# A change to a kernel

A Trainium2 kernel in raw Bass. Each change is traced through the code before it is run; then its result is given, and at the end why.

## The inputs

From the reference program:

~~~python
kernel_name = 'mk_decoder_preln_d2_seqx_r8_51af06'
~~~

The reference program's inputs, by name, type and shape:

~~~text
x: float32 [32, 128, 128]
ctx_1024: float32 [32, 128, 128]
itok_S_0_31: int32 [128]
L0_attn_W_DQ: float32 [64, 8]
L0_attn_W_UQ: float32 [8, 64]
L0_attn_W_DKV: float32 [128, 8]
L0_attn_W_UKV: float32 [16, 128]
L0_attn_W_QR: float32 [64, 8]
L0_attn_W_KR: float32 [64, 8]
L0_attn_W_O: float32 [8, 8]
L0_attn_q_norm_w: float32 [8]
L0_attn_k_norm_w: float32 [8]
L0_xattn_Wq: float32 [128, 128]
L0_xattn_Wkv: float32 [128, 16]
L0_xattn_Wc: float32 [128, 128]
L0_ffn_wf: float32 [128, 128]
L0_ffn_uf: float32 [128, 128]
L0_ffn_bf: float32 [128]
L0_ffn_wi: float32 [128, 128]
L0_ffn_ui: float32 [128, 128]
L0_ffn_bi: float32 [128]
L0_ffn_wc: float32 [128, 128]
L0_ffn_uc: float32 [128, 128]
L0_ffn_bc: float32 [128]
L0_ffn_wo: float32 [128, 128]
L0_ffn_uo: float32 [128, 128]
L0_ffn_bo: float32 [128]
L0_ffn_in_c: float32 [128]
L1_attn_Wq: float32 [128, 128]
L1_attn_bq: float32 [128]
L1_attn_Wk: float32 [128, 128]
L1_attn_bk: float32 [128]
L1_attn_Wv: float32 [128, 128]
L1_attn_bv: float32 [128]
L1_attn_Wp: float32 [128, 128]
L1_attn_bp: float32 [128]
L1_attn_Wo: float32 [128, 128]
L1_attn_bo: float32 [128]
L1_attn_u: float32 [1, 16, 1, 8]
L1_attn_v: float32 [1, 16, 1, 8]
L1_ffn_w_gate: float32 [16, 128]
L1_ffn_w1_e: float32 [16, 64, 128]
L1_ffn_w3_e: float32 [16, 64, 128]
L1_ffn_w2_e: float32 [16, 128, 64]
L1_ffn_w1_s: float32 [128, 128]
L1_ffn_w3_s: float32 [128, 128]
L1_ffn_w2_s: float32 [128, 128]
~~~

## The kernel

This version passes the check below. Parts that the changes do not touch are left out, as marked.

~~~python
from contextlib import ExitStack
import concourse.bass as bass
from concourse import mybir
F32 = mybir.dt.float32
BF16 = mybir.dt.bfloat16
I32 = mybir.dt.int32
ALU = mybir.AluOpType
ACT = mybir.ActivationFunctionType
AX = mybir.AxisListType
NB, S, D = 32, 128, 128
H, HD = 16, 8
R, PT = 4, 4
# ... lines 13 to 26 left out
EX, FW = 16, 64
TILES = EX * FW // 128 + 1
class Phase:
    pass
def wait(eng, sem, count):
    if isinstance(count, int) and count <= 0:
        return
    eng.wait_ge(sem, count)
# ... lines 35 to 64 left out
def decoder(nc, t, out):
    with ExitStack() as ctx:
# ... lines 67 to 75 left out
        psum = ctx.enter_context(nc.psum_tensor("psum", [128, 8, 512], F32))
        bank = [psum[:, i, :] for i in range(8)]
        quads = [b.rearrange("s (p k) -> s p k", p=PT) for b in bank]
# ... lines 79 to 152 left out
        w_o1 = sb("w_o1", [D, D])
        bias_rows = sb("bias_rows", [S, 7, D])
        bias_q = sb("bias_q", [S, 2, D])
        Q, K = 1, 2
        shift_row = sb("shift_row", [S, D])
        posT = sb("posT", [128, H // 2, S], BF16)
        pos_rows = sb("pos_rows", [S, 2, H, S + 1])
        pos_score = sb("pos_score", [S, 2, H, S])
        summed = sb("summed", [S, 2, PT, S])
        topmost = sb("topmost", [S, 2, PT])
        skew = [nc.dram_tensor(f"skew{i}", (H, S * (S + 1)), F32, kind="Internal").ap() for i in range(2)]
        stats4 = sb("stats4", [S, 4, 6])
        meanvar4 = sb("meanvar4", [S, 2, 4, 2])
        meanvar8 = sb("meanvar8", [S, NB // 4, 4, 2])
        vareps4 = sb("vareps4", [S, NB])
        rstd4 = sb("rstd4", [S, NB])
        xn4 = sb("xn4", [S, 4, D])
        itok = sb("itok", [1, S], I32)
        yT = sb("yT", [D, NB, S])
        y_chunk = [hidden[:, 0, :, :], hidden[:, 1, :, :]] + [
            kT[:, i, :, :].rearrange("k t s -> k (t s)").bitcast(F32).rearrange("k (c o) -> k c o", c=4) for i in range(2)]
        projected = yT[:, 0:16, :].rearrange("s (a w) (h d) -> s a w h d", a=4, h=H)
        causalT4 = yT[:, 16:18, :].rearrange("s a k -> s (a k)").bitcast(BF16).rearrange("s (p k) -> s p k", p=PT)
        keysT = seqT[:, 0:16, :].rearrange("k a s -> k (a s)").bitcast(BF16).rearrange("k (a t s) -> k a t s", a=4, t=H // 2)
        shiftedT = seqT[:, 16:24, :].rearrange("k a s -> k (a s)").bitcast(BF16).rearrange("k (a t s) -> k a t s", a=2, t=H // 2)
        w_gate = sb("w_gate", [D, EX])
        w_up1 = sb("w_up1", [D, TILES, 128])
        w_up3 = sb("w_up3", [D, TILES, 128])
        w_down = sb("w_down", [128, TILES, D])
        xT = summed[:, :, :, :]
        scores4 = sb("scores4", [S, 4, EX])
        top = sb("top", [S, 4, 4, 2, 2])
        pair_hi, pair_lo = top[:, :, :, 0, :], top[:, :, :, 1, :]
        best = sb("best", [S, 2, 4, 4])
        group_score = sb("group_score", [S, 4, 4])
        group_gt = sb("group_gt", [S, 4, 4, 4])
        group_eq = sb("group_eq", [S, 4, 4, 4])
        group_rank = sb("group_rank", [S, 4, 4])
        masked = sb("masked", [S, 4, 4, 4])
        scores_space = pos_score[:, :, :, :].rearrange("s a h k -> s (a h k)")
        expert_gt = scores_space[:, 0:1024].rearrange("s (k e f) -> s k e f", k=4, e=EX)
        expert_eq = scores_space[:, 1024:2048].rearrange("s (k e f) -> s k e f", k=4, e=EX)
        weight_rows = scores_space[:, 2048:4096].rearrange("m (a t) -> m a t", a=4)
        expert_rank = sb("expert_rank", [S, 4, EX])
        chosen = sb("chosen", [S, 4, EX])
        total = sb("total", [S, 4])
        combine = sb("combine", [S, 128])
# ... lines 200 to 207 stand in the diff
        k0 = Phase()
        [k0.zero, k0.ones, k0.half, k0.kvzero, k0.wqx, k0.cast, k0.qnws, k0.qkw, k0.fold, k0.carry, k0.mask] = sems(
            "k0", "zero ones half kvzero wqx cast qnws qkw fold carry mask")
        A = Phase()
        [A.proj, A.sq, A.ms, A.mse, A.rr, A.qn, A.qtop, A.kn1, A.kn2, A.kn, A.ktop, A.split, A.hs, A.v,
         A.qT_ps, A.qT, A.kT_ps, A.kT, A.s, A.mx, A.nm, A.again_ps, A.again, A.s2, A.p, A.o, A.on,
         A.x] = sems(
            "a", "proj sq ms mse rr qn qtop kn1 kn2 kn ktop split hs v qT_ps qT kT_ps kT s mx nm again_ps again s2 p o "
            "on x")
        norm = sems("norm", "stats aggr var rstd xn xnT_ps xnT")
        def share_norm(q, base):
            q.base = base
            q.stats, q.aggr, q.var, q.rstd, q.xn, q.xnT_ps, q.xnT = norm
        share_norm(A, 0)
        way_back = sems("back", "oT oT_ps rec")
        def share_back(q, first):
            q.first = first
            q.oT, q.oT_ps, q.rec = way_back
        share_back(A, 0)
        A.weights, A.out_free, A.attn_free = A.p, A.on, A.x
        A.max_bank, A.score_bank, A.out_bank = bank[0:2], bank[2:4], bank[4]
        A.ln_bank, A.proj_bank, A.head_bank, A.key_bank = bank[5], bank[5], bank[6], bank[7]
        A.again_bank = A.head_bank
        A.shared_v, A.stacked = None, True
        B = Phase()
        [B.proj, B.q, B.kv, B.split, B.ks, B.vT_ps, B.v, B.qT_ps, B.qT, B.s, B.mx, B.nm, B.again_ps, B.again,
         B.s2, B.s2b, B.p, B.pb, B.o, B.on, B.aT_ps, B.aT, B.y, B.x] = sems(
            "b", "proj q kv split ks vT_ps v qT_ps qT s mx nm again_ps again s2 s2b p pb o on aT_ps aT y "
            "x")
        share_norm(B, NB)
        share_back(B, NB)
        B.attn_free = B.aT_ps
        B.max_space = psum[:, 0:2, 0:2 * KEYS].rearrange("s b (h k) -> s b h k", h=2)
        B.score_bank, B.sum_bank, B.out_bank, B.ln_bank, B.head_bank = bank[2:4], bank[4], bank[5], bank[6], bank[7]
        B.attn_space, B.y_space = B.head_bank[:, 0:S], B.head_bank[:, S:S + D]
        B.stacked = True
        probs_sum = probs
        C = Phase()
        [C.g, C.g2, C.f, C.c, C.keep, C.fresh, C.cell, C.zero_cell, C.scaled, C.padded, C.z, C.h, C.hT_ps, C.x] = sems(
            "c", "g g2 f c keep fresh cell zero_cell scaled padded z h hT_ps x")
        share_norm(C, 2 * NB)
        C.ln_bank = bank[2]
        STEP_GROUPS = NB // 4
        C.two_bank, C.third_bank = bank[0:2], bank[3:5]
        C.h_bank, C.hT_bank = bank[0:2], bank[3:5]
        P = Phase()
        [P.proj, P.q, P.split, P.v, P.bias, P.qT_ps, P.qT, P.kT_ps, P.kT,
# ... lines 255 to 267 left out
        P.prob_bank, P.out_bank, P.ln_bank, P.pos_bank, P.head_bank = bank[2:4], bank[4], bank[5], bank[6], bank[7]
# ... lines 269 to 282 left out
        E.y_bank = bank[0:2]
# ... lines 284 to 339 left out
            eng.dma_start(matrix(chunk, j), t["ctx_1024"][:, at(layer), :].rearrange("d a o -> d (a o)")).then_inc(sem, 16)
        def stats_in_tail(dve, g):
            n = E.base + g
            wait(dve, P.x, 4 * g + 4)
            wait(dve, E.aggr, n)
            for k in range(4):
                last = dve.bn_stats(stats4[:, k, :], X[:, 4 * g + k, :])
            last.then_inc(E.stats, 1)
            wait(dve, E.stats, n + 1)
            wait(dve, E.var, n)
            dve.memset(carrier[0:1, :], 0.0)
            for k in range(4):
                last = dve.bn_aggr(meanvar8[:, g, k, :], stats4[:, k, :])
            last.then_inc(E.aggr, 1)
            wait(dve, E.aggr, n + 1)
            dve.tensor_scalar(vareps4[:, 4 * g:4 * g + 4].unsqueeze(2), meanvar8[:, g, :, 1:2], LN_EPS, None, ALU.add).then_inc(E.var, 1)
        def rstd_in_tail(pool, g):
            wait(pool, E.var, E.base + g + 1)
            pool.tensor_tensor(out=rstd4[:, 4 * g:4 * g + 4], in0=vareps4[:, 4 * g:4 * g + 4], in1=minus_half[:, 0:4], op=ALU.pow).then_inc(E.rstd, 1)
        def apply_in_tail(eng, g):
            wait(eng, E.rstd, E.base + g + 1)
            for k in range(4):
                last = eng.tensor_scalar(E.xn_spaces[g][:, k:k + 1, :], X[:, 4 * g + k:4 * g + k + 1, :], meanvar8[:, g, k, 0:1],
                                         rstd4[:, 4 * g + k:4 * g + k + 1], ALU.subtract, ALU.mult)
            last.then_inc(E.xn, 1)
        def turn_in_tail(pe, g):
            wait(pe, E.xn, E.base + g + 1)
            wait(pe, E.xnT, E.base + g - 1)
            for k in range(4):
                last = pe.transpose(E.ln_banks[g % 2][:, k * S:(k + 1) * S], E.xn_spaces[g][:, k, :], ident)
            last.then_inc(E.xnT_ps, 1)
        def save_in_tail(act, g):
            slot = in_group_slots(g)
            wait(act, E.xnT_ps, E.base + g + 1)
            if g >= NB // 8:
                wait(act, P.s, (NB - 3 + g - NB // 8) * R)
            act.activation(seqT[:, 4 * slot:4 * slot + 4, :], E.ln_banks[g % 2].rearrange("d (b s) -> d b s", b=4), ACT.Copy).then_inc(E.xnT, 1)
        def turn_group(pe, q, n):
            wait(pe, q.xn, q.base + n + 1)
            wait(pe, q.xnT, q.base + n)
            for k in range(4):
                last = pe.transpose(q.ln_bank[:, k * S:(k + 1) * S], xn4[:, k, :], ident)
            last.then_inc(q.xnT_ps, 1)
        F = Phase()
        [F.gate, F.scores, F.route, F.ties, F.cT_ps, F.cT, F.written, F.h1, F.h3, F.silu, F.gated, F.hid,
         F.y, F.x, F.zeroed] = sems(
            "f", "gate scores route ties cT_ps cT written h1 h3 silu gated hid y x zeroed")
# ... lines 387 to 398 stand in the diff
        [done.out] = sems("done", "out")
        block = ctx.enter_context(nc.Block())
        def ln_stats(dve, q, b, prev):
            prev = prev + q.base
            wait(dve, q.aggr, prev)
            dve.bn_stats(stats[:, :], X[:, at(b), :]).then_inc(q.stats, 1)
            wait(dve, q.stats, prev + 1)
            wait(dve, q.xn, prev)
            wait(dve, q.var, prev)
            dve.memset(carrier[0:1, :], 0.0)
            dve.bn_aggr(meanvar[:, :], stats[:, :]).then_inc(q.aggr, 1)
            wait(dve, q.aggr, prev + 1)
            wait(dve, q.rstd, prev)
            dve.tensor_scalar(vareps[:, :], meanvar[:, 1:2], LN_EPS, None, ALU.add).then_inc(q.var, 1)
        def turn_xn(pe, q, n, free, free_count):
            wait(pe, q.xn, q.base + n + 1)
            wait(pe, free, free_count)
            pe.transpose(q.ln_bank[:, 0:S], xn[:, 0, :], ident).then_inc(q.xnT_ps, 1)
        def save_xnT(act, q, n, dst, free, free_count):
            wait(act, q.xnT_ps, q.base + n + 1)
            wait(act, free, free_count)
            act.activation(dst, q.ln_bank[:, 0:S], ACT.Copy).then_inc(q.xnT, 1)
        def split_heads(pool, which, slots, sem, count, begin):
            src, stack = staged[:, which, :, :], stacks[:, which, :, :].rearrange("s h (t d) -> s h t d", d=HD)
            def part(i):
                first, n, step = slots[i]
                return stack[:, :, first:first + (n - 1) * step + 1:step, :]
            def spread_out(ap, i):
                return ap.unsqueeze(2).broadcast_to([S, H, slots[i][1], HD])
            begin()
            pool.sem_inc(k0.carry, 1)
            pool.tensor_copy(part(0), spread_out(src, 0)).then_inc(sem, 1)
            wait(pool, sem, count + 1)
            pool.tensor_tensor(out=rest[:, :, :], in0=src, in1=part(0)[:, :, 0, :], op=ALU.subtract).then_inc(sem, 1)
            wait(pool, sem, count + 2)
            pool.sem_inc(k0.carry, 1)
            pool.tensor_copy(part(1), spread_out(rest[:, :, :], 1)).then_inc(sem, 1)
            wait(pool, sem, count + 3)
            pool.tensor_tensor(out=part(2)[:, :, 0, :], in0=rest[:, :, :], in1=part(1)[:, :, 0, :], op=ALU.subtract).then_inc(sem, 1)
        def part_slots(which, slots, i):
            first, n, step = slots[i]
            return stacks[:, which, :, :].rearrange("s h (t d) -> s h t d", d=HD)[:, :, first:first + (n - 1) * step + 1:step, :]
        def first_part(act, which, slots, src, sem):
            n = slots[0][1]
            act.activation(part_slots(which, slots, 0), src.unsqueeze(2).broadcast_to([S, H, n, HD]), ACT.Copy).then_inc(sem, 1)
        def other_parts(dve, which, slots, sem, count):
            wait(dve, sem, count)
# ... lines 446 to 562 left out
        def _(sp):
# ... lines 564 to 595 left out
            for dst, name in [(w_up1, "w1"), (w_up3, "w3")]:
                sp.dma_start(dst[:, 0:TILES - 1, :].rearrange("h t m -> h (t m)"),
                             t[f"L1_ffn_{name}_e"].rearrange("h e f -> h (e f)")).then_inc(ld.f, 16)
                sp.dma_start(dst[:, TILES - 1, :], t[f"L1_ffn_{name}_s"]).then_inc(ld.f, 16)
            pairs = t["L1_ffn_w2_e"].rearrange("f (t p) h -> p f t h", p=2)
            for p in range(2):
                sp.dma_start(w_down[p * FW:(p + 1) * FW, 0:TILES - 1, :], pairs[p]).then_inc(ld.f, 16)
            sp.dma_start(w_down[:, TILES - 1, :], t["L1_ffn_w2_s"]).then_inc(ld.f, 16)
# ... lines 604 to 629 left out
            def shift_positions(n, four, left):
                par = four % 2
                later = not isinstance(n, int) or n > 0
                write_rows(n, par, 0)
                if later:
                    read_shifted(n - 1, 1 - par, 2)
                write_rows(n, par, 1)
                if later:
# ... lines 638 to 660 left out
            def read_weights(g, gpar, e):
                wait(sp, F.gated, g * (TILES - 1) + e - 3)
# ... lines 663 to 670 left out
            def weigh_group(g, gpar, left):
# ... lines 672 to 674 left out
                for e in range(TILES - 1):
                    read_weights(g, gpar, e)
                    if e == 4 and (not isinstance(g, int) or g > 0):
                        write_out(g - 1)
            group_pairs(sp, weigh_group)
            write_out(NG - 1)
            sp.wait_ge(done.out, 16 * NG)
        @block.gpsimd
        def _(pool):
# ... lines 684 to 715 left out
            def body(b, four, left):
# ... lines 717 to 722 left out
                if not isinstance(b, int) or b > 0:
# ... lines 724 to 833 left out
            def experts():
# ... lines 835 to 837 left out
                def ties(g):
                    wait(pool, F.route, g * ROUTE_STEPS + EQUAL)
# ... lines 840 to 842 left out
                    wait(pool, F.route, g * ROUTE_STEPS + GREATER)
# ... lines 844 to 848 left out
                with pool.Fori(1, NG - 1) as g:
                    ln_group_rstd(pool, F, g + 1)
                    ties(g)
                ties(NG - 1)
            experts()
        @block.vector
        def _(dve):
# ... lines 856 to 865 left out
            dve.tensor_copy(avT[:, :], bank[0][0:HD, 0:HD]).then_inc(k0.fold, 1)
            dve.wait_ge(k0.fold, 3)
            dve.tensor_copy(small[:, 0:2, :], bank[1][0:HD, 0:2 * HD].rearrange("e (w d) -> e w d", w=2)).then_inc(k0.fold, 1)
            dve.tensor_tensor(small[:, 2, :], bank[1][0:HD, 2 * HD:3 * HD], qnws[0:HD, :], ALU.mult).then_inc(k0.fold, 1)
            dve.tensor_copy(small[:, 3, :], bank[1][0:HD, 3 * HD:4 * HD]).then_inc(k0.fold, 1)
            dve.wait_ge(k0.fold, 7)
            hmask = consts[:, C_HEAD:C_HEAD + H].unsqueeze(2).broadcast_to([128, H, HD])
            for w in range(4):
                dve.tensor_tensor(wblk[:, w, :, :],
                                  bank[2][:, w * HD:(w + 1) * HD].unsqueeze(1).broadcast_to([128, H, HD]),
# ... lines 876 to 922 left out
            def body(b, four, left):
# ... lines 924 to 928 left out
                if not isinstance(b, int) or b > 0:
# ... lines 930 to 984 left out
            def cross_attention():
# ... lines 986 to 1008 left out
                def body(b, four, left):
                    par = four % 2
                    later = not isinstance(b, int) or b > 0
                    if left >= 1:
                        largest(b + 1, 1 - par, 1)
                    if later:
# ... lines 1015 to 1021 left out
                    if later:
# ... lines 1023 to 1166 left out
            def relative_attention():
# ... lines 1168 to 1188 left out
                def body(b, par, left):
                    later = not isinstance(b, int) or b > 0
# ... lines 1191 to 1201 left out
                    if later:
# ... lines 1203 to 1214 left out
                    if later:
# ... lines 1216 to 1249 left out
            def experts():
                def step(g, k, emit):
                    wait(dve, F.route, g * ROUTE_STEPS + k)
# ... lines 1253 to 1262 left out
                by_expert = [S, 4, EX, EX]
                lower_e = consts[:, C_TIE_E:C_TIE_E + EX * EX].rearrange("s (a e f) -> s a e f", a=1, e=EX).broadcast_to(by_expert)
                lower_g = consts[:, C_TIE_G:C_TIE_G + 16].rearrange("s (a g h) -> s a g h", a=1, g=4).broadcast_to(by_group)
                allowed = group_rank[:, :, :].unsqueeze(3).broadcast_to(by_group)
                scores_g = scores4[:, :, :].rearrange("s k (g e) -> s k g e", g=4)
                flat = masked[:, :, :, :].rearrange("s k g e -> s k (g e)")
                ROUTE = [
                    tt(hi, member[:, :, :, 0], member[:, :, :, 1], ALU.max),
                    tt(lo, member[:, :, :, 0], member[:, :, :, 1], ALU.min),
                    tt(best1, hi[:, :, 0], hi[:, :, 1], ALU.max),
                    tt(best2, hi[:, :, 0], hi[:, :, 1], ALU.min),
                    tt(hi[:, :, 0], lo[:, :, 0], lo[:, :, 1], ALU.max),
                    tt(best2, best2, hi[:, :, 0], ALU.max),
                    tt(gscore.rearrange("s k g -> s (k g)"), best1, best2, ALU.add),
                    tt(group_gt[:, :, :, :], gscore.unsqueeze(2).broadcast_to(by_group), gscore.unsqueeze(3).broadcast_to(by_group), ALU.is_gt),
                    tt(group_eq[:, :, :, :], gscore.unsqueeze(2).broadcast_to(by_group), gscore.unsqueeze(3).broadcast_to(by_group), ALU.is_equal),
                    tt(group_eq[:, :, :, :], group_eq[:, :, :, :], lower_g, ALU.mult),
                    tt(group_gt[:, :, :, :], group_gt[:, :, :, :], group_eq[:, :, :, :], ALU.add),
                    lambda: dve.tensor_reduce(group_rank[:, :, :], group_gt[:, :, :, :], AX.X, ALU.add),
                    lambda: dve.tensor_scalar(group_rank[:, :, :], group_rank[:, :, :], 2.0, None, ALU.is_lt),
                    tt(masked[:, :, :, :], scores_g, allowed, ALU.mult),
                    lambda: dve.scalar_tensor_tensor(out=masked[:, :, :, :], in0=allowed, scalar=-1.0, in1=masked[:, :, :, :],
                                                     op0=ALU.add, op1=ALU.add),
                    tt(expert_eq[:, :, :, :], flat.unsqueeze(2).broadcast_to(by_expert), flat.unsqueeze(3).broadcast_to(by_expert), ALU.is_equal),
                    tt(expert_gt[:, :, :, :], flat.unsqueeze(2).broadcast_to(by_expert), flat.unsqueeze(3).broadcast_to(by_expert), ALU.is_gt),
                    lambda: dve.tensor_reduce(expert_rank[:, :, :], expert_gt[:, :, :, :], AX.X, ALU.add),
                    lambda: dve.scalar_tensor_tensor(out=chosen[:, :, :], in0=expert_rank[:, :, :], scalar=4.0, in1=scores4[:, :, :],
                                                     op0=ALU.is_lt, op1=ALU.mult),
                    lambda: dve.tensor_reduce(total[:, :], chosen[:, :, :], AX.X, ALU.add),
                    lambda: dve.tensor_scalar(total[:, :], total[:, :], 1e-6, None, ALU.add),
                    lambda: dve.reciprocal(total[:, :], total[:, :]),
                    tt(combine[:, 0:4 * EX].rearrange("s (e k) -> s k e", k=4), chosen[:, :, :],
                       total[:, :].unsqueeze(2).broadcast_to([S, 4, EX]), ALU.mult),
                ]
                assert len(ROUTE) == ROUTE_STEPS
                def route(g, first, last):
                    for k in range(first, min(last, ROUTE_STEPS)):
                        if k == 0:
                            wait(dve, F.scores, g + 1)
                        if k == RANK:
                            wait(dve, F.ties, 2 * (g + 1))
                        if k == ROUTE_STEPS - 1:
                            wait(dve, F.zeroed, 1)
                            wait(dve, F.cT_ps, g)
                        step(g, k, ROUTE[k])
                def tile(g, gpar, p):
                    n, par = g * TILES + p, (gpar + p) % 2
# ... lines 1310 to 1317 stand in the diff
                        wait(dve, F.weights[(p - 1) % 4], F.weights_before + 32 * (2 * g + (p - 1) // 4 + 1))
                        wait(dve, F.silu, n + 1)
# ... lines 1320 to 1336 stand in the diff
                            ln_group_stats(dve, F, g + 2, par)
                        if left >= 2 and p == 6:
                            ln_group_apply(dve, F, g + 2, par)
                add_rows(0)
                dve.wait_ge(E.x, 1)
                ln_group_stats(dve, F, 0, 0)
                add_rows(1)
                ln_group_apply(dve, F, 0, 0)
                dve.wait_ge(E.x, 2)
                ln_group_stats(dve, F, 1, 1)
                add_rows(2)
                add_rows(3)
                ln_group_apply(dve, F, 1, 1)
                route(0, 0, 17)
                wait(dve, F.route, EQUAL)
                dve.tensor_tensor(expert_eq[:, :, :, :], expert_eq[:, :, :, :], lower_e, ALU.mult).then_inc(F.ties, 1)
                wait(dve, F.ties, 1)
                wait(dve, F.route, GREATER)
                dve.tensor_tensor(expert_gt[:, :, :, :], expert_gt[:, :, :, :], expert_eq[:, :, :, :], ALU.add).then_inc(F.ties, 1)
                route(0, 17, ROUTE_STEPS)
                for g in range(4, NG):
                    add_rows(g)
                dve.wait_ge(E.x, NG)
                group_pairs(dve, body)
                residual_y4(NG - 1)
            experts()
        @block.scalar
        def _(act):
            def square_heads(n):
                wait(act, A.proj, n + 1)
                wait(act, A.ms, n)
                act.activation(squares[:, :, :].rearrange("s h d -> s (h d)"), A.proj_bank[:, 0:2 * D], ACT.Square).then_inc(A.sq, 1)
            def save_projected(n, four):
                wait(act, A.proj, n + 1)
                wait(act, A.v, n - 3)
                wait(act, A.qn, n - 3)
                wait(act, A.kn, n - 3)
                act.activation(projected[:, four, :, :, :].rearrange("s w h d -> s (w h d)"), A.proj_bank, ACT.Copy).then_inc(A.hs, 1)
            def top_query(n, par):
                wait(act, A.qn, n + 1)
                wait(act, A.again_ps, n - 1)
                first_part(act, par, LEFT_SLOTS, staged[:, par, :, :], A.qtop)
            def top_key(n):
                wait(act, A.kn, n + 1)
                wait(act, A.kT_ps, n)
                first_part(act, KEY, RIGHT_SLOTS, staged[:, KEY, :, :], A.ktop)
            def save_queries(n, par):
# ... lines 1384 to 1396 left out
            def body(b, four, left):
                par = four % 2
                if not isinstance(b, int) or b > 0:
# ... lines 1400 to 1439 left out
            def cross_attention():
# ... lines 1441 to 1476 left out
                def body(b, four, left):
                    par = four % 2
                    later = not isinstance(b, int) or b > 0
                    if later:
# ... lines 1481 to 1487 left out
                    if later:
# ... lines 1489 to 1515 left out
            def recurrence():
# ... lines 1517 to 1526 left out
                def body(g, left):
                    for k in range(4):
                        activate(4 * g + k, k % 2)
                        if left >= 1 and k == 1 and (not isinstance(g, int) or g > 0):
# ... lines 1531 to 1549 left out
            def relative_attention():
# ... lines 1551 to 1570 left out
                def body(b, four, left):
                    par = four % 2
                    later = not isinstance(b, int) or b > 0
                    if later:
# ... lines 1575 to 1592 left out
                    if later:
# ... lines 1594 to 1617 left out
                squash(5, 1)
                stage(1, 1)
                act.wait_ge(C.x, 2)
                save_qT(0, 0)
                save_kT(0, 0)
                save_rows(0, 0, 0)
                squash(6, 0)
                squash(7, 1)
                save_rows(0, 0, 1)
                save_rows(0, 0, 2)
                save_xnT(act, P, 2, xnT[:, :], P.proj, 2)
                save_rows(0, 0, 3)
                stage(2, 2)
                save_qT(1, 1)
                save_kT(1, 1)
                for r in range(R - 1):
                    save_rows(1, 1, r)
                body_quads(act, body, tail=1)
                save_outT(act, P, NB - 1)
                save_in_tail(act, 3)
                save_attnT(act, P, NB - 1)
            relative_attention()
            def position_weights():
                for g in range(4, NB // 4):
                    save_in_tail(act, g)
                def save_y(i):
                    wait(act, E.mm, i + 1)
                    wait(act, E.written[i % 4], 16 * (NB + i // 4))
                    act.activation(y_chunk[i % 4].rearrange("b c o -> b (c o)"), E.y_bank[i % 2], ACT.Copy).then_inc(E.ev, 1)
                for i in range(CHUNKS):
                    save_y(i)
            position_weights()
            def experts():
                def save_group(g, gpar):
                    wait(act, F.xnT_ps, F.base + g + 1)
                    act.activation(xT[:, gpar, :, :].rearrange("d b s -> d (b s)"), F.ln_bank, ACT.Copy).then_inc(F.xnT, 1)
                def gate(g):
                    wait(act, F.gate, g + 1)
                    wait(act, F.route, g * ROUTE_STEPS)
                    act.activation(scores4[:, :, :].rearrange("s k e -> s (k e)"), F.gate_bank[:, 0:4 * EX], ACT.Sigmoid)\
                       .then_inc(F.scores, 1)
                def save_combine(g, gpar):
                    wait(act, F.cT_ps, g + 1)
                    wait(act, F.written, 16 * (g - 1))
                    act.activation(combineT[:, gpar, :], F.gate_bank[:, 0:S], ACT.Copy).then_inc(F.cT, 1)
                def tile(g, gpar, p):
                    n, par = g * TILES + p, (gpar + p) % 2
# ... lines 1665 to 1678 stand in the diff
                            gate(g + 1)
                act.wait_ge(E.x, 1)
                save_group(0, 0)
                gate(0)
                group_pairs(act, body)
            experts()
        @block.tensor
        def _(pe):
            pe.wait_ge(ld.c, 16)
            pe.wait_ge(ld.w, LOADS)
            pe.matmul(bank[0][0:HD, 0:HD], w_ukvT[:, HD:2 * HD], w_dkv[:, :], start=True, stop=True).then_inc(k0.fold, 1)
            pe.matmul(bank[1][0:HD, 0:HD], w_dq[:, :], w_uqT[:, :], start=True, stop=True)
            pe.matmul(bank[1][0:HD, HD:2 * HD], w_dkv[:, :], w_ukvT[:, 0:HD], start=True, stop=True)
            pe.matmul(bank[1][0:HD, 2 * HD:3 * HD], w_kr[:, :], w_qr[:, :], start=True, stop=True)
            pe.wait_ge(k0.cast, 2)
            pe.transpose(A.key_bank.bitcast(BF16)[:, 0:S], causal4[:, 0, :], identb[:, :]).then_inc(k0.mask, 1)
            pe.wait_ge(k0.fold, 2)
            pe.matmul(bank[1][0:HD, 3 * HD:4 * HD], avT[:, :], w_oT[:, :], start=True, stop=True).then_inc(k0.fold, 1)
            pe.wait_ge(k0.fold, 6)
            pe.matmul(bank[2][:, 0:4 * HD], consts[0:HD, C_REP:C_REP + 128], small[:, :, :].rearrange("e w d -> e (w d)"),
                      start=True, stop=True).then_inc(k0.fold, 1)
            def project(n):
                wait(pe, A.xnT, n + 1)
                pe.matmul(A.proj_bank, xnT[:, :], wblk[:, :, :, :].rearrange("e w h d -> e (w h d)"),
                          start=True, stop=True).then_inc(A.proj, 1)
            def turn_normed(n):
                wait(pe, A.sq, n)
                turn_xn(pe, A, n, A.hs, n)
            def masks(n, r):
                for k in range(2):
                    wait(pe, A.mx, n * R + r + k - 1)
                    pe.matmul(A.max_bank[k], identb[:, :], causal4[:, :, :].rearrange("s p k -> s (p k)"),
                              start=True, stop=False, skip_group_check=True)
            def masks_turned(n, r):
                for k in range(2):
                    wait(pe, A.p, n * R + r + k - 1)
                    pe.matmul(A.score_bank[k], identb[:, :], causalT4[:, :, :].rearrange("s p k -> s (p k)"),
                              start=True, stop=False, skip_group_check=True)
            def scores(n, par, four, r):
                if r == 0:
                    wait(pe, A.qT, n + 1)
                    wait(pe, A.kT, n + 1)
                made = [None, None]
                for p in range(PT):
                    for k in range(2):
                        made[k] = pe.matmul(A.max_bank[k][:, p * S:(p + 1) * S], rows_of(qT[:, par, :, :], r + k, p),
                                            rows_of(keysT[:, four, :, :], r + k, p), start=False, stop=(p == PT - 1),
                                            skip_group_check=True)
                made[0].then_inc(A.s, 1)
                made[1].then_inc(A.s, 1)
# ... lines 1729 to 1753 left out
            def body(b, four, left):
# ... lines 1755 to 1761 left out
                if not isinstance(b, int) or b > 0:
# ... lines 1763 to 1807 left out
            def cross_attention():
# ... lines 1809 to 1879 left out
                def body(b, four, left):
                    par, next_four, after_four = four % 2, (four + 1) % 4, (four + 2) % 4
                    later = not isinstance(b, int) or b > 0
# ... lines 1883 to 1887 left out
                    if later:
# ... lines 1889 to 1895 left out
                    if later:
# ... lines 1897 to 1899 left out
                    if later:
# ... lines 1901 to 1933 left out
            def recurrence():
# ... lines 1935 to 1952 left out
                def body(g, left):
                    for k in range(4):
# ... lines 1955 to 1958 left out
                        if left >= 1 and k == 0 and (not isinstance(g, int) or g > 0):
# ... lines 1960 to 1970 left out
                turn_group(pe, C, 0)
                turn_group(pe, C, 1)
# ... lines 1973 to 2000 left out
            def relative_attention():
# ... lines 2002 to 2054 left out
                def body(b, four, left):
                    par, after, on = four % 2, (four + 1) % 4, (four + 2) % 4
                    later = not isinstance(b, int) or b > 0
# ... lines 2058 to 2062 left out
                    if later:
# ... lines 2064 to 2084 left out
                    elif left >= 1:
                        score(b + 1, after, 0)
                    if later:
# ... lines 2088 to 2094 left out
                    if later:
# ... lines 2096 to 2098 left out
                    elif left >= 1:
# ... lines 2100 to 2139 left out
                score(0, 0, 0)
                score(0, 0, 1)
                body_quads(pe, body, tail=1)
                turn_out(pe, P, NB - 1)
                turn_in_tail(pe, 3)
                turn_attn(pe, P, NB - 1)
                output(pe, P, NB - 1, w_o1[:, :])
            relative_attention()
            def position_weights():
                for g in range(4, NB // 4):
                    turn_in_tail(pe, g)
                def multiply(i, chunk):
                    wait(pe, E.early, 16 * EARLY)
                    if chunk == 6:
                        wait(pe, E.late6, 16 * (7 * 16 - EARLY))
                    if chunk == 7:
                        wait(pe, E.late7, 16 * 16)
                    wait(pe, E.ev, i - 1)
                    for j in range(16):
                        a, c = j % 4, j // 4
                        last = pe.matmul(E.y_bank[i % 2][a * NB:(a + 1) * NB, c * D:(c + 1) * D], seqT[:, :, 16 * chunk + j],
                                         matrix(chunk, j), start=True, stop=True)
                    last.then_inc(E.mm, 1)
                pe.wait_ge(E.xnT, E.base + NB // 4)
                pe.wait_ge(P.x, NB)
                for i, chunk in enumerate(ORDER):
                    multiply(i, chunk)
            position_weights()
            def experts():
                def gate(g, gpar):
                    wait(pe, F.xnT, F.base + g + 1)
                    wait(pe, F.cT, g)
                    for k in range(4):
                        last = pe.matmul(F.gate_bank[:, k * EX:(k + 1) * EX], xT[:, gpar, k, :], w_gate[:, :], start=True, stop=True)
                    last.then_inc(F.gate, 1)
                def turn_combine(g):
                    wait(pe, F.route, (g + 1) * ROUTE_STEPS)
                    wait(pe, F.scores, g + 1)
                    pe.transpose(F.gate_bank[:, 0:S], combine[:, :], ident).then_inc(F.cT_ps, 1)
                def first_up(g, gpar, p):
                    n, par = g * TILES + p, (gpar + p) % 2
                    x = xT[:, gpar, :, :].rearrange("d b s -> d (b s)")
                    if p == 2:
                        wait(pe, F.silu, n - 1)
                    else:
                        wait(pe, F.gated, g * (TILES - 1) + {0: -1, 1: 0}.get(p, p - 2))
                    pe.matmul(F.h1_bank[par], w_up1[:, tile_of(p), :], x, start=True, stop=True).then_inc(F.h1, 1)
# ... lines 2187 to 2219 stand in the diff
                pe.wait_ge(E.x, 1)
# ... lines 2221 to 2226 stand in the diff
        'L0_attn_W_DQ', 'L0_attn_W_UQ', 'L0_attn_W_DKV', 'L0_attn_W_UKV', 'L0_attn_W_QR', 'L0_attn_W_KR',
        'L0_attn_W_O', 'L0_attn_q_norm_w', 'L0_attn_k_norm_w', 'L0_xattn_Wq', 'L0_xattn_Wkv', 'L0_xattn_Wc',
        'L0_ffn_wf', 'L0_ffn_uf', 'L0_ffn_bf', 'L0_ffn_wi', 'L0_ffn_ui', 'L0_ffn_bi', 'L0_ffn_wc', 'L0_ffn_uc',
        'L0_ffn_bc', 'L0_ffn_wo', 'L0_ffn_uo', 'L0_ffn_bo', 'L0_ffn_in_c', 'L1_attn_Wq', 'L1_attn_bq',
        'L1_attn_Wk', 'L1_attn_bk', 'L1_attn_Wv', 'L1_attn_bv', 'L1_attn_Wp', 'L1_attn_bp', 'L1_attn_Wo',
        'L1_attn_bo', 'L1_attn_u', 'L1_attn_v', 'L1_ffn_w_gate', 'L1_ffn_w1_e', 'L1_ffn_w3_e', 'L1_ffn_w2_e',
        'L1_ffn_w1_s', 'L1_ffn_w3_s', 'L1_ffn_w2_s']
_TURNED = ['ctx_1024', 'L0_ffn_wf', 'L0_ffn_wi', 'L0_ffn_wc', 'L0_ffn_wo', 'L0_ffn_uf', 'L0_ffn_ui', 'L0_ffn_uc',
           'L0_ffn_uo', 'L1_ffn_w_gate', 'L1_ffn_w1_s', 'L1_ffn_w3_s', 'L1_ffn_w2_s', 'L1_ffn_w1_e', 'L1_ffn_w2_e', 'L1_ffn_w3_e',
           'L0_attn_W_UQ', 'L0_attn_W_UKV', 'L0_attn_W_O']
def _constants(np):
    c = np.zeros((128, C_END), np.float32)
    c[:, C_ID:C_ID + 128] = np.eye(128)
    q, k = np.arange(128)[:, None], np.arange(128)[None, :]
    c[:, C_CAUSAL:C_CAUSAL + 128] = np.where(k > q, -1e30, 0.0)
    c[:, C_HEAD:C_HEAD + H] = (q // HD == np.arange(H)[None, :])
    c[0:HD, C_REP:C_REP + 128] = (k % HD == np.arange(HD)[:, None])
    pos, idx = np.arange(S, dtype=np.float32), np.arange(D // 2, dtype=np.float32)
    inv = (np.float32(1.0) / np.float32(10000.0) ** (np.float32(2.0) * idx / np.float32(D))).astype(np.float32)
    ang = pos[None, :] * inv[:, None]
    c[:, C_SIN:C_SIN + S] = np.concatenate([np.sin(ang), np.cos(ang)], 0)
    c[:, C_TIE_G:C_TIE_G + 16] = np.tril(np.ones((4, 4)), -1).reshape(1, -1)
    c[:, C_TIE_E:C_TIE_E + EX * EX] = np.tril(np.ones((EX, EX)), -1).reshape(1, -1)
    part = np.array([3, 1, 2, 1, 2, 1, 0, 0])[np.arange(128) // HD % 8]
    c[:, C_PARTS], c[:, C_PARTS + 1] = np.where(part >= 2, -1, 0), np.where(part == 3, -1, 0)
    return c
def _spread(np):
    e, col = np.arange(EX)[:, None], np.arange(EX * FW)[None, :]
    return np.tile((col // FW == e).astype(np.float32), (3, 1))
def kernel(**inputs):
    import numpy as _np
    import concourse.bacc as _bacc
    from concourse import mybir as _mybir
    from concourse.bass_utils import run_bass_kernel_spmd as _run
    nc = _bacc.Bacc("TRN2", target_bir_lowering=False, num_devices=1)
    arrays, tensors = {}, {}
    given = {name: _np.ascontiguousarray(inputs[name]) for name in _INS}
    for name in _TURNED:
        given[name] = _np.ascontiguousarray(_np.moveaxis(given[name], -1, 0))
    given["consts"] = _constants(_np)
    given["spread"] = _spread(_np)
    for name, a in given.items():
        arrays[f"in_{name}_dram"] = a
        tensors[name] = nc.dram_tensor(f"in_{name}_dram", a.shape, _mybir.dt.from_np(a.dtype), kind="ExternalInput").ap()
    out = nc.dram_tensor("out_0_dram", (NB, S, D), _mybir.dt.float32, kind="ExternalOutput").ap()
    decoder(nc, tensors, out)
    r = _run(nc, [arrays], core_ids=[0])
    return r.results[0]["out_0_dram"]
~~~

## The check

Each version is built for the chip and then run in the instruction-level simulator with its race detector on. The run must end, and the outputs must be finite and agree with the reference within bounds. A version can fail by a data race, a semaphore race, a deadlock, NaN or inf, wrong values, a read of memory that it has not written, or a refusal by the build. The simulator fills memory that was never written with NaN and refuses most reads of bytes that still belong to an earlier tile.

## Change 1, to the kernel above

~~~diff
--- before.py
+++ after.py
@@ -200,8 +200,8 @@
         combineT = sb("combineT", [128, 2, S])
         combine_rows = [nc.dram_tensor(f"combine_rows{i}", (EX, 4 * S), F32, kind="Internal").ap() for i in range(2)]
         rows_space = pos_rows[:, :, :, :].rearrange("s a h k -> s (a h k)")
-        silu = rows_space[:, 0:1024].rearrange("m (a t) -> m a t", a=2)
-        hidden_a = rows_space[:, 1024:2048].rearrange("m (a t) -> m a t", a=2)
+        silu = rows_space[:, 0:512]
+        hidden_a = rows_space[:, 512:2048].rearrange("m (a t) -> m a t", a=3)
         gated = rows_space[:, 2048:2560]
         ld = Phase()
         [ld.x, ld.w, ld.c, ld.b, ld.g, ld.d, ld.e, ld.f] = sems("ld", "x w c b g d e f")
@@ -387,12 +387,12 @@
         F.weights = P.skewed
         F.weights_before = 16 * (NB + CHUNKS // 4)
         share_norm(F, 3 * NB + NB // 2)
-        F.h1_bank, F.h3_bank = bank[0:2], bank[2:4]
+        F.h1_bank, F.h3_bank = bank[0:2], bank[2:5]
         F.y_bank, F.ln_bank, F.gate_bank = bank[5], bank[6], bank[7]
         NG = NB // 4
         ROUTE_STEPS = 23
         EQUAL, GREATER, RANK = 16, 17, 17
-        ROUTE_AT = {2: (0, 8), 3: (8, 15), 4: (15, 16), 5: (16, 17), 7: (17, ROUTE_STEPS)}
+        ROUTE_AT = {2: (0, 8), 3: (8, 16), 4: (16, 17), 6: (17, 18), 7: (18, ROUTE_STEPS)}
         def tile_of(p):
             return TILES - 1 if p == 0 else p - 1
         done = Phase()
@@ -1310,8 +1310,8 @@
                     if p == 0:
                         wait(dve, F.silu, n + 1)
                         wait(dve, F.h3, n + 1)
-                        wait(dve, F.y, n - 1)
-                        dve.tensor_tensor(hidden_a[:, par, :], silu[:, 0, :], F.h3_bank[par], ALU.mult).then_inc(F.hid, 1)
+                        wait(dve, F.y, n - 2)
+                        dve.tensor_tensor(hidden_a[:, p % 3, :], silu, F.h3_bank[p % 3], ALU.mult).then_inc(F.hid, 1)
                     else:
                         routed = g * (TILES - 1) + p - 1
                         wait(dve, F.hid, n)
@@ -1320,17 +1320,17 @@
                         dve.tensor_tensor(gated[:, :], weight_rows[:, (p - 1) % 4, :], F.h1_bank[par], ALU.mult).then_inc(F.gated, 1)
                         wait(dve, F.gated, routed + 1)
                         wait(dve, F.h3, n + 1)
-                        wait(dve, F.y, n - 1)
-                        dve.tensor_tensor(hidden_a[:, par, :], gated[:, :], F.h3_bank[par], ALU.mult).then_inc(F.hid, 1)
+                        wait(dve, F.y, n - 2)
+                        dve.tensor_tensor(hidden_a[:, p % 3, :], gated[:, :], F.h3_bank[p % 3], ALU.mult).then_inc(F.hid, 1)
                 def residual_y4(g):
                     wait(dve, F.y, (g + 1) * TILES)
                     dve.tensor_tensor(X[:, at(4 * g, 4), :], X[:, at(4 * g, 4), :],
                                       F.y_bank.rearrange("s (b d) -> s b d", b=4), ALU.add).then_inc(F.x, 1)
                 def body(g, par, left):
-                    if not isinstance(g, int) or g > 0:
-                        residual_y4(g - 1)
                     for p in range(TILES):
                         tile(g, par, p)
+                        if p == 1 and (not isinstance(g, int) or g > 0):
+                            residual_y4(g - 1)
                         if left >= 1 and p in ROUTE_AT:
                             route(g + 1, *ROUTE_AT[p])
                         if left >= 2 and p == 1:
@@ -1665,14 +1665,14 @@
                     wait(act, F.h1, n + 1)
                     if p == 0:
                         wait(act, F.hid, n - 1)
-                    act.activation(silu[:, 0, :] if p == 0 else F.h1_bank[par], F.h1_bank[par], ACT.Silu).then_inc(F.silu, 1)
+                    act.activation(silu if p == 0 else F.h1_bank[par], F.h1_bank[par], ACT.Silu).then_inc(F.silu, 1)
                 def body(g, par, left):
                     for p in range(TILES):
                         tile(g, par, p)
-                        if isinstance(g, int) and g == 0 and p == 1:
+                        if isinstance(g, int) and g == 0 and p == 2:
                             save_combine(0, 0)
-                        if (not isinstance(g, int) or g > 0) and p == 0:
-                            save_combine(g, par)
+                        if left >= 1 and p == TILES - 1:
+                            save_combine(g + 1, 1 - par)
                         if left >= 1 and p == 0:
                             save_group(g + 1, 1 - par)
                         if left >= 1 and p == 1:
@@ -2187,33 +2187,32 @@
                 def second_up(g, gpar, p):
                     n, par = g * TILES + p, (gpar + p) % 2
                     x = xT[:, gpar, :, :].rearrange("d b s -> d (b s)")
-                    wait(pe, F.hid, n - 1)
-                    pe.matmul(F.h3_bank[par], w_up3[:, tile_of(p), :], x, start=True, stop=True).then_inc(F.h3, 1)
+                    wait(pe, F.hid, n - 2)
+                    pe.matmul(F.h3_bank[p % 3], w_up3[:, tile_of(p), :], x, start=True, stop=True).then_inc(F.h3, 1)
                 def down(g, gpar, p):
                     n, par = g * TILES + p, (gpar + p) % 2
                     if p == 0:
                         wait(pe, F.x, g)
                     wait(pe, F.hid, n + 1)
                     for b in range(4):
-                        last = pe.matmul(F.y_bank[:, b * D:(b + 1) * D], hidden_a[:, par, b * S:(b + 1) * S], w_down[:, tile_of(p), :],
+                        last = pe.matmul(F.y_bank[:, b * D:(b + 1) * D], hidden_a[:, p % 3, b * S:(b + 1) * S], w_down[:, tile_of(p), :],
                                          start=(p == 0 and b == 0), stop=(p == TILES - 1 and b == 3), skip_group_check=True)
                     last.then_inc(F.y, 1)
                 def body(g, par, left):
                     later = not isinstance(g, int) or g > 0
-                    first_up(g, par, 0)
-                    if later:
-                        turn_combine(g)
-                    second_up(g, par, 0)
-                    if later:
-                        down(g - 1, 1 - par, TILES - 1)
-                    if left >= 1:
-                        turn_group(pe, F, g + 1)
-                    for p in range(1, TILES):
+                    for p in range(TILES):
                         first_up(g, par, p)
+                        if left >= 1 and p == TILES - 1:
+                            turn_combine(g + 1)
                         second_up(g, par, p)
-                        if not later and p == 1:
+                        if not later and p == 2:
                             turn_combine(0)
-                        down(g, par, p - 1)
+                        if p >= 2:
+                            down(g, par, p - 2)
+                        elif later:
+                            down(g - 1, 1 - par, TILES - 2 + p)
+                        if left >= 1 and p == 0:
+                            turn_group(pe, F, g + 1)
                         if left >= 1 and p == 1:
                             gate(g + 1, 1 - par)
                 pe.wait_ge(ld.f, LOADS_F)
@@ -2221,6 +2220,7 @@
                 turn_group(pe, F, 0)
                 gate(0, 0)
                 group_pairs(pe, body)
+                down(NG - 1, 1, TILES - 2)
                 down(NG - 1, 1, TILES - 1)
             experts()
 _INS = ['x', 'ctx_1024', 'itok_S_0_31',
~~~

### Trace

1. Hunks in order.
- `silu` shrinks to `rows_space[:, 0:512]`; `hidden_a` becomes three slots over 512:2048; `gated` stays at 2048:2560.
- `F.h3_bank` grows to `bank[2:5]`; `ROUTE_AT` moves route steps between tiles.
- DVE `tile`: `F.y` wait becomes n−2; `hidden_a` and `F.h3_bank` are indexed `p % 3`.
- DVE `body`: `residual_y4(g - 1)` moves behind tile 1.
- ACT: `silu` renamed; `save_combine(0, 0)` moves to p=2; `save_combine(g + 1, 1 - par)` runs after p=8.
- PE: `second_up` waits `F.hid` n−2 and writes bank `p % 3`; `down` lags two tiles; `turn_combine(g + 1)` runs at p=8; `turn_combine(0)` at p=2; one more closing `down`.

2. Shapes. TILES = 16·64/128 + 1 = 9 and NG = 8. Since 9 % 3 = 0, `p % 3` equals `n % 3` across groups. Each slot is 1536/3 = 512 fp32, matching a bank. The ranges 0:512, 512:2048 and 2048:2560 are disjoint and no space is added. Banks: h1 0–1, h3 2–4, y 5, ln 6, gate 7, all distinct.

3. Bank 4 is newly written, first at n=2. Is its earlier use finished? `P.out_bank` is `bank[4]`; PE passes `pe.wait_ge(P.x, NB)` and `pe.wait_ge(E.x, 1)` before the experts phase, and `second_up(0, 0, 2)` waits `F.hid` ≥ 0 only. `P.x` = NB is the end of that phase's residual chain. The E bank assignments at lines 269 to 282 are left out; `pe.wait_ge(E.xnT, E.base + NB // 4)` covers the readers of `E.ln_banks`.

4. h3 ring. `second_up` n overwrites the bank read by the `F.hid` product n−3. That product is increment number n−2, and the wait is `wait(pe, F.hid, n - 2)`. For n=3 the wait is 1 (product 0, bank 2); for n=71 it is 69 (product 68, 68 % 3 = 71 % 3 = 2). Exact. The reader waits `F.h3` ≥ n+1.

5. `hidden_a` ring. DVE tile n overwrites the slot read by `down` n−3; `F.y` rises once per `down`, so `wait(dve, F.y, n - 2)` is exact provided the downs run in order of n. Group 0 issues n=0..6 at p=2..8; group 1 issues `down(0, ·, 7)` at p=0, `down(0, ·, 8)` at p=1, then n=9. The end adds n=70 and 71. Total 72, in order; `residual_y4(7)` waits 72 and is met.

6. `silu` buffer. ACT at p=0 waits `F.hid` ≥ n−1, which covers product n−9, the last reader.

7. `y_bank`. `down(g, ·, 0)` has `start` on b=0 and waits `F.x` ≥ g, now at PE p=2. `residual_y4(g - 1)` follows DVE tile(g,1) and waits `F.y` ≥ 9g, given by `down(g-1, ·, 8)` at PE p=1, which needs only `F.hid` ≥ 9g. PE reaches p=2 through `first_up` (`F.silu` ≥ n−1) and `second_up` (`F.hid` ≥ 9g+0... n−2 = 9g). DVE tile(g,1) waits `F.y` ≥ 9g−1, from PE p=0. No cycle, and the bank is read between the last accumulate and the next start.

8. Group 0 start: can `turn_combine(0)` at p=2 come too late? DVE tile(0,1) waits `F.weights[0]`, which SP delivers after `save_combine(0, 0)`. ACT issues that after its tile(0,2), which waits `F.h1` ≥ 3. PE `first_up(0, 0, 2)` waits `F.silu` ≥ 1, given by ACT tile 0. `second_up(0, 0, 2)` waits `F.hid` ≥ 0, skipped. `turn_combine(0)` waits `F.route` ≥ 23 and `F.scores` ≥ 1, both from the DVE and ACT prologues. Then `down(0, 0, 0)` needs `F.hid` ≥ 1, from DVE tile 0. The chain runs through.

9. h1 bank at p=2. `first_up(g, ·, 2)` writes the bank of tile 0, whose only reader is the ACT Silu into SBUF: `F.silu` ≥ n−1 = 9g+1 covers it. Unchanged and sufficient.

10. Gate bank 7, group 0. PE order is now `gate(0)`, `gate(1)` at p=1, `turn_combine(0)` at p=2. In the passing order `turn_combine(0)` stood before `gate(1)` within p=1. `gate(1, 1)` waits `F.xnT` ≥ base+2 and `wait(pe, F.cT, g)` with g=1. `F.cT` is incremented only by ACT `save_combine`, `.then_inc(F.cT, 1)`. Does `F.cT` reach 1 before PE stands at that wait?

11. `save_combine(0, 0)` begins with `wait(act, F.cT_ps, g + 1)`, so `F.cT_ps` ≥ 1. `F.cT_ps` is incremented only by the transpose in `turn_combine`. The first such call is `if not later and p == 2: turn_combine(0)`, which PE reaches only after `if left >= 1 and p == 1: gate(g + 1, 1 - par)`. For g=0, seven groups remain, so `left >= 1` holds. PE blocks at `F.cT` ≥ 1 in p=1 and never issues `first_up(0, 0, 2)` or `turn_combine(0)`. This corrects step 8, which passed over the `gate(1)` call that stands between p=1 and p=2.

12. The ACT side. After tile(0,1) ACT calls `gate(1)`, waiting `F.gate` ≥ 2, which PE never gives, as `F.gate` is 1. ACT stops there, before tile(0,2) and `save_combine(0, 0)`. No other printed line increments `F.cT`; the ACT prologue is `save_group(0, 0)`, `gate(0)`, `group_pairs`, and the PE prologue is `turn_group(pe, F, 0)`, `gate(0, 0)`, `group_pairs`. The cycle is PE → `F.cT` → ACT `save_combine(0, 0)` → `F.cT_ps` → PE, closed on every schedule. The body of `group_pairs` is left out; the `isinstance(g, int) and g == 0` tests show that group 0 arrives as an integer.

13. Does a race come before the stall? Up to it PE writes banks 0, 1 (h1), 2, 3 (h3), 6 and 7; bank 4 is not yet touched. `turn_group(pe, F, 1)` waits `q.xn` ≥ base+2 and `q.xnT` ≥ base+1. ACT writes `silu` at 0:512 and Silu in place on bank 1; DVE tile 0 writes `hidden_a[:, 0, :]` at 512:1024 after `F.silu` and `F.h3` ≥ 1. Those bytes of `pos_rows` were last used in the position-weights phase, ahead of the `E.x` waits each engine passes. DVE then stops in tile(0,1) on `F.weights[0]`. Nothing unordered is met first.

14. Remaining places. Later groups: `turn_combine(g + 1)` at p=8 waits `F.route` ≥ 23(g+2), reached after DVE tile 7, which needs `F.h3` ≥ 9g+8 and `F.y` ≥ 9g+5, both given earlier. `gate(g + 2)` at the next p=1 needs `F.cT` ≥ g+2, from ACT after tile 8; that order holds. `ROUTE_AT` covers steps 0 to 22 without gap, and RANK=17 at p=6 waits `F.ties`, fed by steps 15 and 16 at p=3 and 4. Operands keep their engines, dtypes and one PSUM input, so the build has nothing new to refuse.

15. Weighing. The three-slot rings, the y bank and the later groups close on their waits. The one fault is certain: `gate(1, 1)` waits on `F.cT` ≥ 1 ahead of the `turn_combine(0)` that alone can lead to it. The forecast is a deadlock in the first group of the experts phase.

Verdict before the run: it deadlocks (chance of passing: 2 in 100).

### Result

The version deadlocked.

~~~text
DeadlockException: Deadlock detected!
simulate(): machine quiescent with 29 timeline(s) still parked — deadlock:
  Core 0: ACT waits for PE, PE waits for ACT.
  The program has branches, so an instruction said to be still to come may never run.
  Core 0: ACT is stuck at I-10430 (EventSemaphore, just before kernel.py:1657): f_gate (Sem237) is 1 and must be >= 2. PE I-16605 (Matmult, kernel.py:2173) would add 1, but comes 3 instructions after I-16602, where PE is stuck; 4 more instructions would add to it.
  Core 0: PE is stuck at I-16602 (Matmult, kernel.py:2173): f_cT (Sem242) is 0 and must be >= 1. ACT I-10435 (Activation, kernel.py:1662) would add 1, but comes 5 instructions after I-10430, where ACT is stuck; 5 more instructions would add to it.
  Core 0: PL is stuck at I-3882 (RegisterAlu, just before kernel.py:308): norm_var (Sem149) is 114 and must be >= 115. DVE I-7139 (
~~~

## Trying a fix

Steps 10 to 12 found it: PE holds `f_cT` 0 against 1 in `gate(1, 1)`, ACT holds `f_gate` 1 against 2. Both `turn_combine(0)` and `save_combine(0, 0)` return to p == 1; moving either alone leaves the cycle. PL's `norm_var` wait is downstream.

~~~diff
--- before.py
+++ after.py
@@ -1670,5 +1670,5 @@
                     for p in range(TILES):
                         tile(g, par, p)
-                        if isinstance(g, int) and g == 0 and p == 2:
+                        if isinstance(g, int) and g == 0 and p == 1:
                             save_combine(0, 0)
                         if left >= 1 and p == TILES - 1:
@@ -2206,5 +2206,5 @@
                             turn_combine(g + 1)
                         second_up(g, par, p)
-                        if not later and p == 2:
+                        if not later and p == 1:
                             turn_combine(0)
                         if p >= 2:
~~~

At p == 1 PE now transposes before `gate(1, 1)`, and ACT saves `combine` before its own `gate(1)`, so `F.cT` reaches 1 and `F.gate` reaches 2. No count or buffer changes, and the lagged downs and three-slot rings stay. The remaining risk is a fault that the stall hid, in the later groups' order or in left-out SP lines; the printed waits of those groups close. Chance of passing: 90 in 100.

The patched version passed the check.

The run confirms that this pair of moves ends the deadlock and that no second fault shows in the check; the patched version was not run on a chip. The patch cures the fault by restoring order on both engines. It gives up the change's delay of the first transpose and save to p == 2. That both hunks are needed rests on the code alone. Both calls could also follow the prologue's gate calls, untried.

## Why change 1 failed

The rule comes from the code: an engine stops at a wait, so the increment it needs must not depend on its own later instructions. Before the change, `turn_combine(0)` and `save_combine(0, 0)` stood ahead of both gate calls within p=1. A chip would hang too (not run): the Trainium skill, "Debugging Trainium Hangs", lists unsatisfiable semaphore waits as a cause of hangs.

The trace in hindsight. Steps 10 to 12 decided it, and the message bears them out. Step 8 was false: "The chain runs through"; step 11 corrected it. Step 3 rested on left-out bank assignments, step 8 on the left-out body of `read_weights`, step 12 on `group_pairs`, and step 13 on the left-out uses of `pos_rows`; the stall agrees with group 0 arriving as an integer with `left >= 1`. The patched version keeps the rings and waits of steps 4 to 7 and the later groups' order of step 14, so the simulator accepts them.

To carry over. When a change moves a call that leads to an increment to a later place on its engine, list every wait that now stands before it on the same engine and check that none needs an increment that follows from the moved call, on each engine of the handshake.
